# A change to a kernel

A Trainium2 kernel in Tile for eight cores. Each change is traced through the code before it is run; then its result is given, and at the end why.

## The inputs

From the reference program:

~~~python
kernel_name = 'mk_conv_seq_d2_conv_nhwc256_4ca787'
~~~

The reference program's inputs, by name, type and shape, before any split over the cores:

~~~text
x: bfloat16 [4, 64, 256, 256]
L0_conv_z: bfloat16 [1, 256, 33]
L0_conv_Xw1: bfloat16 [33, 64]
L0_conv_Xb1: bfloat16 [64]
L0_conv_Xw2: bfloat16 [64, 64]
L0_conv_Xb2: bfloat16 [64]
L0_conv_Xw3: bfloat16 [64, 64]
L0_conv_Xb3: bfloat16 [64]
L0_conv_Xwo: bfloat16 [64, 64]
L0_conv_Xfreq: bfloat16 [1, 64]
L0_conv_Yw1: bfloat16 [33, 64]
L0_conv_Yb1: bfloat16 [64]
L0_conv_Yw2: bfloat16 [64, 64]
L0_conv_Yb2: bfloat16 [64]
L0_conv_Yw3: bfloat16 [64, 64]
L0_conv_Yb3: bfloat16 [64]
L0_conv_Ywo: bfloat16 [64, 64]
L0_conv_Yfreq: bfloat16 [1, 64]
L0_conv_bias: bfloat16 [64]
L1_conv_weights: bfloat16 [64, 256, 256]
L1_conv_gamma: bfloat16 [64]
L1_conv_beta: bfloat16 [64]
~~~

## The kernel

This version passes the check below.

~~~python
import math
import numpy as np
from concourse import bass, mybir
from concourse.kernels.custom_comms.operand import get_peer_info
from concourse.libnrt import ArmIdentity
BF = mybir.dt.bfloat16
F32 = mybir.dt.float32
I32 = mybir.dt.int32
ALU = mybir.AluOpType
ACT = mybir.ActivationFunctionType
E = mybir.EngineType
NCH = 8
NB = 4
SLOTS = 1
C8 = ("core_a", "core_b", "hbm")
TWO_PI = 2.0 * math.pi
def input_shard_spec():
    return {
        "x": (None, C8, None, None),
        "L0_conv_Xwo": (None, C8),
        "L0_conv_Ywo": (None, C8),
        "L0_conv_bias": (C8,),
        "L1_conv_weights": (C8, None, None),
        "L1_conv_gamma": (C8,),
        "L1_conv_beta": (C8,),
    }
def _decay_table():
    t = np.linspace(0.0, 1.0, 256).astype(np.float32)
    hi, lo = math.log(0.01) / 0.3, math.log(0.01) / 1.5
    deltas = np.linspace(lo, hi, 64).astype(np.float32)
    dec = np.exp(-t[None, :] * np.abs(deltas)[:, None]).astype(np.float32)
    return np.concatenate([dec / 512.0, dec], axis=1).astype(np.float32)
def _cores():
    return {ArmIdentity(k, n=128).logical: ArmIdentity(k, n=128).pa for k in range(128)}
def kernel(tc, ins, outs):
    nc = tc.nc
    out = outs[0]
    x = ins["x"]
    ap = lambda h: h[(slice(None),) * len(h.shape)]
    inp = lambda n: ap(ins["L0_conv_" + n])
    pa_of = _cores()
    pid = nc.gpsimd.partition_id()
    dec_dram = nc.inline_tensor(_decay_table(), name="decay_table")
    import contextlib
    with contextlib.ExitStack() as st:
        const = st.enter_context(tc.sbuf_pool(name="const", bufs=1))
        work = st.enter_context(tc.sbuf_pool(name="work", bufs=3))
        pa = st.enter_context(tc.psum_pool(name="pa", bufs=2))
        py = st.enter_context(tc.psum_pool(name="py", bufs=4))
        pg = st.enter_context(tc.psum_pool(name="pg", bufs=1))
        pm = st.enter_context(tc.psum_pool(name="pm", bufs=1))
        st.enter_context(tc.manual_schedule(engines={E.PE, E.DVE, E.Activation, E.Pool, E.SP}))
        T = lambda shape, dt, name: const.tile(shape, dt, name=name)
        rcv = [[T([128, NB, 2, 256], BF, f"rcv{r}_{k}") for k in range(SLOTS)] for r in range(1, 8)]
        xs = [T([128, NB, 2, 256], BF, f"x{c}") for c in range(NCH)]
        zs = T([128, 2, 33], BF, "zs")
        w1 = T([33, 128], BF, "w1")
        w2 = T([128, 128], BF, "w2")
        w3 = T([128, 128], BF, "w3")
        wo = T([128, 2, 8], BF, "wo")
        freq = T([128, 1], BF, "freq")
        brow = T([1, 3, 128], BF, "brow")
        onesr = T([1, 128], BF, "onesr")
        dec = T([8, 2, 256], F32, "dec")
        chv = T([128, 3, NCH], BF, "chv")
        chf = T([128, 4, NCH], F32, "chf")
        ident = T([128, 128], BF, "ident")
        junk = T([128, 256], BF, "junk")
        mark = T([1, 64], BF, "mark")
        ones = T([128, 128], F32, "ones")
        epst = T([128, 1], F32, "epst")
        dummy = T([128, 1], F32, "dummy")
        g = T([8, 2, 384], BF, "g")
        wraw = T([128, NCH, 2, 256], BF, "wraw")
        toe = T([128, NCH, 2, 256], BF, "toe")
        wt = T([128, NCH, 2, 256], BF, "wt")
        bi = T([128, NCH, 128], BF, "bi")
        W = ins["L1_conv_weights"]
        def load_x(c, i, eng=nc.sync):
            eng.dma_start(out=xs[c][:, :, i, :], in_=x[:, c, i * 128:(i + 1) * 128, :].rearrange("b p d -> p b d"))
        def load_w(c, eng=nc.sync):
            eng.dma_start(out=wraw[:, c], in_=W[c].rearrange("(h p) t -> p h t", p=128))
        col = lambda n: inp(n).rearrange("(p o) -> p o", o=1)
        row = lambda n: inp(n).rearrange("(o p) -> o p", o=1)
        def load_b(i, v, eng=nc.sync):
            eng.dma_start(out=brow[:, i, v * 64:(v + 1) * 64], in_=row("XY"[v] + f"b{i + 1}"))
        nc.vector.memset(ident[:], 0.0)
        nc.vector.memset(epst[:], 1e-5)
        nc.vector.memset(w2[:], 0.0)
        nc.vector.memset(onesr[:], 1.0)
        nc.vector.memset(junk[:], 0.0)
        nc.vector.memset(w3[:], 0.0)
        nc.vector.memset(wo[:], 0.0)
        nc.vector.memset(g[:, :, 0:128], 0.0)
        nc.vector.memset(ones[:], 1.0 / (NB * 256 * 256))
        nc.gpsimd.affine_select(out=ident[:], in_=ident[:], compare_op=ALU.not_equal, fill=1.0, base=0,
                                pattern=[[-1, 128]], channel_multiplier=1)
        nc.gpsimd.dma_start(out=freq[0:64, :], in_=inp("Xfreq")[0].rearrange("(p o) -> p o", o=1))
        nc.gpsimd.dma_start(out=freq[64:128, :], in_=inp("Yfreq")[0].rearrange("(p o) -> p o", o=1))
        load_b(1, 0, nc.gpsimd)
        load_b(1, 1, nc.gpsimd)
        load_x(0, 1, nc.gpsimd)
        load_b(2, 0, nc.gpsimd)
        load_b(2, 1, nc.gpsimd)
        load_x(1, 1, nc.gpsimd)
        def load_v(i, n):
            v = inp(n) if i == 0 else ap(ins["L1_conv_" + n])
            nc.gpsimd.dma_start(out=chv[:, i, :], in_=bass.AP(v.tensor, v.offset, [[0, 128], [1, NCH]]))
        load_v(0, "bias")
        nc.gpsimd.dma_start(out=dec[:], in_=dec_dram[bass.ds(pid * 8, 8), :])
        load_x(2, 0, nc.gpsimd)
        load_v(1, "gamma")
        load_v(2, "beta")
        nc.scalar.dma_start(out=w1[:, 64:128], in_=inp("Yw1"))
        nc.scalar.activation(out=dummy[:], in_=epst[:], func=ACT.Sin)
        nc.sync.dma_start(out=zs[:], in_=inp("z")[0].rearrange("(j p) e -> p j e", p=128))
        nc.sync.dma_start(out=w1[:, 0:64], in_=inp("Xw1"))
        load_b(0, 0)
        load_b(0, 1)
        load_x(0, 0)
        nc.sync.dma_start(out=w2[0:64, 0:64], in_=inp("Xw2"))
        nc.sync.dma_start(out=w2[64:128, 64:128], in_=inp("Yw2"))
        load_x(1, 0)
        nc.sync.dma_start(out=w3[64:128, 64:128], in_=inp("Yw3"))
        nc.sync.dma_start(out=w3[0:64, 0:64], in_=inp("Xw3"))
        load_x(2, 1)
        nc.sync.dma_start(out=wo[0:64, 0, :], in_=inp("Xwo"))
        nc.sync.dma_start(out=wo[64:128, 1, :], in_=inp("Ywo"))
        load_w(0)
        load_w(1)
        load_x(3, 0)
        load_w(2)
        wtile = pg.tile([128, 256], F32, name="gr")
        def warm(k, n=256):
            for _ in range(k):
                nc.tensor.matmul(wtile[:, 0:n], lhsT=ident[:], rhs=junk[:, 0:n], start=True, stop=True)
        fs = T([128, 1], F32, "fs")
        hh = []
        warm(1)
        for j in range(2):
            zp = pa.tile([33, 128], BF, name="u_ps")
            nc.tensor.transpose(zp[:], zs[:, j, :], ident[:])
            t = T([33, 128], BF, f"zT{j}")
            nc.vector.tensor_copy(out=t[:], in_=zp[:])
            hh.append(t)
        warm(2)
        nc.vector.tensor_scalar(out=fs[:], in0=freq[:], scalar1=1.0 / TWO_PI, scalar2=None, op0=ALU.mult)
        pools = ((pa, "u_ps"), (py, "y_ps"), (pa, "u_ps"))
        pre = lambda i: [pools[i][0].tile([128, 128], F32, name=pools[i][1]) for _ in range(2)]
        def bias_mm(ps, i):
            for j in range(2):
                nc.tensor.matmul(ps[j][:], lhsT=brow[:, i, :], rhs=onesr[:], start=(i > 0), stop=(i == 0))
        ps = nxt = pre(0)
        for i, w in enumerate((w1, w2, w3)):
            for j in range(2):
                nc.tensor.matmul(ps[j][:], lhsT=w[:], rhs=hh[j][:], start=(i == 0), stop=(i > 0))
            if i == 0:
                bias_mm(ps, 0)
            if i < 2:
                nxt = pre(i + 1)
                bias_mm(nxt, i + 1)
            else:
                warm(3)
            rnd = [work.tile([128, 128], I32, name=f"rnd{j}") for j in range(2)]
            nc.vector.tensor_scalar(out=rnd[0][:], in0=ps[0][:], scalar1=fs[:], scalar2=None, op0=ALU.mult)
            nc.scalar.activation(out=rnd[1][:], in_=ps[1][:], func=ACT.Identity, scale=fs[:])
            hh = []
            for j in range(2):
                f = work.tile([128, 128], F32, name=f"fr{j}")
                nc.vector.scalar_tensor_tensor(out=f[:], in0=ps[j][:], scalar=fs[:], in1=rnd[j][:], op0=ALU.mult, op1=ALU.subtract)
                t = T([128, 128], BF, f"h{i}{j}")
                nc.scalar.activation(out=t[:], in_=f[:], func=ACT.Sin, scale=TWO_PI)
                hh.append(t)
            ps = nxt
        gps = [[py.tile([8, 128], F32, name="y_ps") for _ in range(2)] for _ in range(2)]
        for j in range(2):
            for v in range(2):
                nc.tensor.matmul(gps[v][j][:], lhsT=wo[:, v, :], rhs=hh[j][:], start=True, stop=True)
        nc.scalar.activation(out=dummy[:], in_=epst[:], func=ACT.Abs_reciprocal_sqrt)
        def bias_diag(c):
            nc.vector.tensor_scalar(out=bi[:, c, :], in0=ident[:], scalar1=chf[:, 0, c:c + 1], scalar2=None, op0=ALU.mult)
        def load_toe(c, v, eng):
            src = g[c:c + 1, v, 128:384]
            eng.dma_start(out=toe[:, c, v, :], in_=bass.AP(src.tensor, src.offset, [list(src.ap[0]), [-1, 128], [1, 256]]))
        nc.vector.tensor_scalar(out=bi[:, 0, :], in0=ident[:], scalar1=chv[:, 0, 0:1], scalar2=None, op0=ALU.mult)
        for v in range(2):
            for j in range(2):
                sl = slice(j * 128, (j + 1) * 128)
                nc.vector.tensor_tensor(out=g[:, v, 128 + j * 128:256 + j * 128], in0=gps[v][j][:], in1=dec[:, v, sl], op=ALU.mult)
            load_toe(0, v, (nc.sync, nc.gpsimd)[v])
        nc.vector.tensor_copy(out=chf[:, 0:3, :], in_=chv[:])
        nc.vector.tensor_scalar(out=chf[:, 3, :], in0=chv[:, 1, :], scalar1=2.0, scalar2=None, op0=ALU.mult)
        bias_diag(1)
        bias_diag(2)
        for c in (1, 2, 3):
            for v in range(2):
                load_toe(c, v, nc.gpsimd)
        load_x(3, 1)
        for c in (4, 5, 6):
            load_w(c - 1)
            for i in range(2):
                load_x(c, i)
                load_toe(c, i, nc.sync)
        def wtrans(c):
            tp = pm.tile([128, 2, 256], BF, name="pmt")
            for s in range(2):
                for t in range(2):
                    nc.tensor.transpose(tp[:, t, s * 128:(s + 1) * 128], wraw[:, c, s, t * 128:(t + 1) * 128], ident[:])
            nc.scalar.activation(out=wt[:, c], in_=tp[:], func=ACT.Copy)
        S = {}
        def chan(c):
            if c not in S:
                S[c] = dict(x1=work.tile([128, NB, 2, 256], BF, name="x1"), s1=work.tile([128, NB * 2], F32, name="s1"),
                            red=work.tile([128, NB * 2], F32, name="red"), st=work.tile([128, 8], F32, name="st"))
            return S[c]
        def stage1(n, eng=None):
            c, b = divmod(n, NB)
            R, xb = toe[:, c, 0, :], xs[c][:, b]
            u_ps = pm.tile([128, 2, 256], F32, name="pmt") if n == 1 else pa.tile([128, 2, 256], F32, name="u_ps")
            for m in range(2):
                nc.tensor.matmul(u_ps[:, m, :], lhsT=xb[:, 0, m * 128:(m + 1) * 128], rhs=R, start=True, stop=False)
                nc.tensor.matmul(u_ps[:, m, 128:256], lhsT=xb[:, 1, m * 128:(m + 1) * 128], rhs=R[:, 0:128], start=False, stop=True)
            ut = work.tile([128, 2, 256], BF, name="ut")
            if c == 0 or (b % 2 if eng is None else eng == "v"):
                nc.vector.tensor_copy(out=ut[:], in_=u_ps[:])
            else:
                nc.scalar.activation(out=ut[:], in_=u_ps[:], func=ACT.Copy)
            S["u", n] = ut
        def biasx(n):
            c, b = divmod(n, NB)
            y_ps = py.tile([128, 2, 256], F32, name="y_ps")
            nc.tensor.matmul(y_ps[:], lhsT=bi[:, c, :], rhs=xs[c][:, b], start=True, stop=False)
            S["y", n] = y_ps
        def stage2(n, eng="a"):
            c, b = divmod(n, NB)
            if ("y", n) not in S:
                biasx(n)
            Q, ut, y_ps, d = toe[:, c, 1, :], S.pop(("u", n)), S["y", n], chan(c)
            for i in range(2):
                sl = slice(i * 128, (i + 1) * 128)
                nc.tensor.matmul(y_ps[:, i, :], lhsT=ut[:, 0, sl], rhs=Q, start=False, stop=False)
                nc.tensor.matmul(y_ps[:, i, 128:256], lhsT=ut[:, 1, sl], rhs=Q[:, 0:128], start=False, stop=(i == 1))
            for i in range(2):
                acc = d["s1"][:, 2 * b + i:2 * b + i + 1]
                if eng[i % len(eng)] == "a":
                    nc.scalar.activation(out=d["x1"][:, b, i, :], in_=y_ps[:, i, :], func=ACT.Identity, accum_out=acc)
                else:
                    nc.vector.tensor_scalar(out=d["x1"][:, b, i, :], in0=y_ps[:, i, :], scalar1=1.0, scalar2=0.0, op0=ALU.mult, op1=ALU.add, accum_out=acc)
        def stage3(n, g=True):
            c, b = divmod(n, NB)
            d = chan(c)
            x1 = d["x1"]
            v_ps = S.pop(("y", n))
            for t in range(2):
                for s in range(2):
                    nc.tensor.matmul(v_ps[:, s, :], lhsT=wt[:, c, t, s * 128:(s + 1) * 128], rhs=x1[:, b, t, :], start=(t == 0 and s == 0), stop=(t == 1 and s == 1))
            if g and b < NB - NSQ[c]:
                gram(n)
                if b == NB - 1 - NSQ[c]:
                    gram_sum(c)
            if b >= NB - NSQ[c]:
                square(n)
            for s in range(2):
                jk = work.tile([128, 256], BF, name="jk")
                nc.vector.scalar_tensor_tensor(out=jk[:], in0=v_ps[:, s, :], scalar=1.0 / 32.0, in1=x1[:, b, s, :], op0=ALU.mult, op1=ALU.mult,
                                               accum_out=d["red"][:, 2 * b + s:2 * b + s + 1])
        NSQ = [2, 2] + [1] * (NCH - 2)
        def gram(n):
            c, b = divmod(n, NB)
            d = chan(c)
            if b == 0:
                d["gr"] = pg.tile([128, 256], F32, name="gr")
            for i in range(2):
                for j in range(2):
                    blk = d["x1"][:, b, i, j * 128:(j + 1) * 128]
                    nc.tensor.matmul(d["gr"][:, 0:128], lhsT=blk, rhs=blk, start=(b == 0 and i == 0 and j == 0), stop=(b == NB - 1 - NSQ[c] and i == 1 and j == 1))
        def gram_sum(c):
            d = S[c]
            nc.vector.memset(d["st"][:, 2:3], 0.0)
            gj = work.tile([128, 128], F32, name="gj")
            nc.vector.scalar_tensor_tensor(out=gj[:], in0=d["gr"][:, 0:128], scalar=0.25, in1=ident[:], op0=ALU.mult, op1=ALU.mult,
                                           accum_out=d["st"][:, 1:2])
        def square(n):
            c, b = divmod(n, NB)
            d = S[c]
            if b < NB - 1:
                return
            sj = work.tile([128, 2 * NB], F32, name="sj")
            nc.scalar.activation(out=sj[:], in_=d["s1"][:], func=ACT.Copy, scale=-0.5, accum_out=d["st"][:, 0:1])
            sq = const.tile([128, 2, 2, 256], BF, name="sq") if c == 0 else S["sq"]
            S["sq"] = sq
            k = NSQ[c]
            nc.scalar.activation(out=sq[:, 0:k], in_=d["x1"][:, NB - k:NB], func=ACT.Square, scale=0.5, accum_out=d["st"][:, 3:4])
        def pre_sum(c):
            d = S[c]
            d["sp"] = pm.tile([128, 2], F32, name="pmt")
            for i in range(2):
                nc.tensor.matmul(d["sp"][:], lhsT=ones[:], rhs=d["st"][:, 2 * i:2 * i + 2], start=(i == 0), stop=False)
        def finish(c):
            d = S.pop(c)
            x1, s1, red, st4 = d["x1"], d["s1"], d["red"], d["st"]
            u = work.tile([128, 2 * NB], F32, name="su")
            w_ = work.tile([128, 2 * NB], F32, name="sw")
            nc.vector.scalar_tensor_tensor(out=u[:], in0=red[:], scalar=256.0, in1=s1[:], op0=ALU.mult, op1=ALU.add, accum_out=st4[:, 6:7])
            nc.vector.scalar_tensor_tensor(out=w_[:], in0=u[:], scalar=1.0, in1=red[:], op0=ALU.mult, op1=ALU.mult, accum_out=st4[:, 7:8])
            sp = d["sp"]
            nc.tensor.matmul(sp[:], lhsT=ones[:], rhs=st4[:, 6:8], start=False, stop=True)
            mv = work.tile([128, 4], F32, name="mv")
            nc.vector.tensor_scalar(out=mv[:, 0:1], in0=sp[:, 0:1], scalar1=sp[:, 0:1], scalar2=sp[:, 1:2], op0=ALU.mult, op1=ALU.subtract)
            nc.scalar.activation(out=mv[:, 1:2], in_=mv[:, 0:1], func=ACT.Abs_reciprocal_sqrt, scale=-4.0, bias=epst[:])
            nc.scalar.activation(out=mv[:, 2:3], in_=mv[:, 1:2], func=ACT.Identity, scale=chf[:, 1, c:c + 1])
            tg = work.tile([128, 2 * NB], F32, name="tg")
            rb = work.tile([128, 2 * NB], F32, name="rb")
            nc.vector.tensor_scalar(out=tg[:], in0=red[:], scalar1=sp[:, 0:1], scalar2=chf[:, 3, c:c + 1], op0=ALU.subtract, op1=ALU.mult)
            nc.vector.tensor_scalar(out=rb[:], in0=tg[:], scalar1=mv[:, 1:2], scalar2=chf[:, 2, c:c + 1], op0=ALU.mult, op1=ALU.add)
            return d, mv, rb
        def affine(c, d, mv, rb):
            x1 = d["x1"]
            for b in range(NB):
                for i in range(2):
                    q = 2 * b + i
                    if (b, i) in ((0, 1), (2, 0), (3, 1))[:3 if c == 0 else 2]:
                        nc.scalar.activation(out=xs[c][:, b, i, :], in_=x1[:, b, i, :], func=ACT.Identity, scale=mv[:, 2:3], bias=rb[:, q:q + 1])
                    else:
                        nc.vector.tensor_scalar(out=xs[c][:, b, i, :], in0=x1[:, b, i, :], scalar1=mv[:, 2:3], scalar2=rb[:, q:q + 1], op0=ALU.mult, op1=ALU.add)
        N = NCH * NB
        wtrans(0)
        d0 = chan(0)
        half = lambda t: [t[0][:], t[1][:]]
        y0 = half([py.tile([128, 256], F32, name="y_ps"), pg.tile([128, 256], F32, name="gr")])
        for i in range(2):
            nc.tensor.matmul(y0[i], lhsT=bi[:, 0, :], rhs=xs[0][:, 0, i, :], start=True, stop=False)
        biasx(1)
        biasx(2)
        wtrans(1)
        biasx(3)
        def u_mm(dst, n, m):
            R, xb = toe[:, 0, 0, :], xs[0][:, n]
            nc.tensor.matmul(dst, lhsT=xb[:, 0, m * 128:(m + 1) * 128], rhs=R, start=True, stop=False)
            nc.tensor.matmul(dst[:, 128:256], lhsT=xb[:, 1, m * 128:(m + 1) * 128], rhs=R[:, 0:128], start=False, stop=True)
        u0 = half([pa.tile([128, 256], F32, name="u_ps") for _ in range(2)])
        for m in range(2):
            u_mm(u0[m], 0, m)
        ut = work.tile([128, 2, 256], BF, name="ut")
        nc.vector.tensor_copy(out=ut[:, 0, :], in_=u0[0])
        nc.scalar.activation(out=ut[:, 1, :], in_=u0[1], func=ACT.Copy)
        stage1(1)
        U = {2: pa.tile([128, 2, 256], F32, name="u_ps")}
        u_mm(U[2][:, 0, :], 2, 0)
        Q = toe[:, 0, 1, :]
        for i in range(2):
            sl = slice(i * 128, (i + 1) * 128)
            nc.tensor.matmul(y0[i], lhsT=ut[:, 0, sl], rhs=Q, start=False, stop=False)
            nc.tensor.matmul(y0[i][:, 128:256], lhsT=ut[:, 1, sl], rhs=Q[:, 0:128], start=False, stop=True)
        nc.scalar.activation(out=d0["x1"][:, 0, 0, :], in_=y0[0], func=ACT.Identity, accum_out=d0["s1"][:, 0:1])
        nc.vector.tensor_scalar(out=d0["x1"][:, 0, 1, :], in0=y0[1], scalar1=1.0, scalar2=0.0, op0=ALU.mult, op1=ALU.add, accum_out=d0["s1"][:, 1:2])
        u_mm(U[2][:, 1, :], 2, 1)
        S["u", 2] = work.tile([128, 2, 256], BF, name="ut")
        nc.scalar.activation(out=S["u", 2][:], in_=U[2][:], func=ACT.Copy)
        stage1(3)
        stage2(1)
        for t in range(2):
            for s in range(2):
                nc.tensor.matmul(y0[s], lhsT=wt[:, 0, t, s * 128:(s + 1) * 128], rhs=d0["x1"][:, 0, t, :], start=(t == 0), stop=(t == 1))
        for s in range(2):
            jk = work.tile([128, 256], BF, name="jk")
            nc.vector.scalar_tensor_tensor(out=jk[:], in0=y0[s], scalar=1.0 / 32.0, in1=d0["x1"][:, 0, s, :], op0=ALU.mult, op1=ALU.mult,
                                           accum_out=d0["red"][:, s:s + 1])
        stage2(2, "av")
        stage2(3)
        stage3(1, False)
        gram(0)
        stage3(2, False)
        gram(1)
        gram_sum(0)
        stage3(3)
        stage1(4)
        pre_sum(0)
        stage1(5, "a")
        biasx(4)
        affine(0, *finish(0))
        for arm in tc.SwitchCoreId(n=128, engines=[E.SP]):
            src = onesr[0:1, 0:64] if arm.logical % 8 == 0 else xs[0][0:1, 3, 1, 64:128]
            nc.sync.dma_start(out=mark[:], in_=src)
            for i in range(2):
                load_x(7, i)
                load_toe(7, i, nc.sync)
            load_w(6)
            load_w(7)
        stage2(4, "v")
        biasx(5)
        stage2(5)
        stage1(6, "v")
        stage1(7, "a")
        biasx(6)
        biasx(7)
        stage3(4)
        stage2(6)
        stage2(7)
        stage3(5)
        stage3(6)
        stage3(7)
        stage1(8, "a")
        stage2(8)
        pre_sum(1)
        stage1(9, "a")
        affine(1, *finish(1))
        wtrans(2)
        for n in range(2 * NB, N):
            c, b = divmod(n, NB)
            if n + 2 < N:
                stage1(n + 2)
            if n + 1 < N:
                stage2(n + 1)
            stage3(n)
            if b == 1 and c + 1 < NCH:
                wtrans(c + 1)
                bias_diag(c + 1)
            if b == NB - 1:
                pre_sum(c)
                affine(c, *finish(c))
        def store(ch, t, bs=slice(0, NB)):
            for i in range(2):
                nc.sync.dma_start(out=out[bs, ch, i * 128:(i + 1) * 128, :].rearrange("b p d -> p b d"), in_=t[:, bs, i, :])
        def store_image(ch, t, b):
            nc.sync.dma_start(out=out[b, ch].rearrange("(i p) d -> p i d", p=128), in_=t[:, b])
        NS = 7 * SLOTS
        NC_ = NS + 1
        ORDER = (1, 2, 4, 3, 5, 6, 7)
        with tc.collective(replica_groups=[list(range(8))], shared_outs=[t[:] for q in rcv for t in q], sems=NC_ + 2) as cc:
            def rsem(r, k):
                return cc.sems[(r - 1) * SLOTS + k % SLOTS]
            def pieces(r, k):
                if k == 0 and r == ORDER[0]:
                    return [(cc.sems[NC_], slice(0, 1)), (cc.sems[NC_ + 1], slice(1, 2)), (rsem(r, k), slice(2, 4))]
                if k == 0 and r == ORDER[1]:
                    return [(rsem(r, k), slice(0, 1)), (rsem(r, k), slice(1, 2)), (rsem(r, k), slice(2, 4))]
                return [(rsem(r, k), slice(0, NB))]
            for arm in tc.SwitchCoreId(n=128, engines=[E.Pool, E.SP]):
                rank = arm.logical % 8
                chip = arm.logical - rank
                if rank == 0:
                    cc.wait_entry_barrier(synchronizes=[])
                    seq = [(r, k) for k in range(NCH) for r in (0,) + ORDER]
                    for k in range(1, NCH):
                        i = seq.index((0, k))
                        seq[i - 1], seq[i] = seq[i], seq[i - 1]
                    for r, k in seq:
                        if r == 0 and k == 0:
                            store_image(k, xs[k], 0)
                            store(k, xs[k], slice(1, NB))
                        elif r == 0:
                            store(k, xs[k])
                        else:
                            src = pa_of[chip + r]
                            n = bin(get_peer_info(src, arm.pa).peer_dma_mask).count("1")
                            slot = rcv[r - 1][k % SLOTS]
                            parts = pieces(r, k)
                            if len({id(sem) for sem, _ in parts}) == 1:
                                n *= len(parts)
                                parts = [(parts[0][0], slice(0, NB))]
                            for sem, bs in parts:
                                cc.wait_inc(sem, n, acquire=[slot[:, bs]])
                                if bs.stop - bs.start == 1:
                                    store_image(NCH * r + k, slot, bs.start)
                                else:
                                    store(NCH * r + k, slot, bs)
                            if k + SLOTS < NCH:
                                back = get_peer_info(arm.pa, src)
                                cc.remote_sem_update(cc.sems[NS], pid=src.pnc, routing_id=src.rid,
                                                     dma_engine_mask=back.peer_dma_mask & -back.peer_dma_mask, release=[slot[:]])
                else:
                    dst = pa_of[chip]
                    info = get_peer_info(arm.pa, dst)
                    def send(sem, slot, t, bs):
                        cc.remote_dma(slot[:, bs], t[:, bs], remote_sem=sem, pid=dst.pnc, routing_id=dst.rid, dma_engine_mask=info.peer_dma_mask)
                    for k in range(NCH):
                        slot = rcv[rank - 1][k % SLOTS]
                        if k >= SLOTS:
                            cc.wait_inc(cc.sems[NS], 1, block_collective=True)
                        if k < SLOTS:
                            place = max(0, ORDER.index(rank) - 2 * (k == 0))
                            last = xs[k][:, 3, 1, 0:1]
                            for _ in range(place):
                                nc.gpsimd.tensor_copy(out=last, in_=last)
                        for sem, bs in pieces(rank, k):
                            send(sem, slot, xs[k], bs)
~~~

## The check

Each version is built for the chip and then run in the instruction-level simulator with its race detector on. The run must end, and the outputs must be finite and agree with the reference within bounds. A version can fail by a data race, a semaphore race, a deadlock, NaN or inf, wrong values, a read of memory that it has not written, or a refusal by the build. The simulator fills memory that was never written with NaN and refuses most reads of bytes that still belong to an earlier tile. Tile gives a tile its slot at its first write; tiles of one tag take their slots in the order in which the code first writes them, while other ready work may be reordered; a deadlock over slots is found when the kernel is built.

## Change 1, to the kernel above

~~~diff
--- before.py
+++ after.py
@@ -278,6 +278,10 @@
             d = S[c]
             nc.vector.memset(d["st"][:, 2:3], 0.0)
             gj = work.tile([128, 128], F32, name="gj")
+            if c == 0:
+                nc.gpsimd.tensor_tensor(out=gj[:], in0=d["gr"][:, 0:128], in1=ident[:], op=ALU.mult)
+                d["gj"] = gj
+                return
             nc.vector.scalar_tensor_tensor(out=gj[:], in0=d["gr"][:, 0:128], scalar=0.25, in1=ident[:], op0=ALU.mult, op1=ALU.mult,
                                            accum_out=d["st"][:, 1:2])
         def square(n):
@@ -291,6 +295,8 @@
             S["sq"] = sq
             k = NSQ[c]
             nc.scalar.activation(out=sq[:, 0:k], in_=d["x1"][:, NB - k:NB], func=ACT.Square, scale=0.5, accum_out=d["st"][:, 3:4])
+            if "gj" in d:
+                nc.scalar.activation(out=d["gj"][:], in_=d["gj"][:], func=ACT.Copy, scale=0.25, accum_out=d["st"][:, 1:2])
         def pre_sum(c):
             d = S[c]
             d["sp"] = pm.tile([128, 2], F32, name="pmt")
@@ -375,10 +381,11 @@
         gram_sum(0)
         stage3(3)
         stage1(4)
+        stage1(5, "a")
         pre_sum(0)
-        stage1(5, "a")
+        done0 = finish(0)
         biasx(4)
-        affine(0, *finish(0))
+        affine(0, *done0)
         for arm in tc.SwitchCoreId(n=128, engines=[E.SP]):
             src = onesr[0:1, 0:64] if arm.logical % 8 == 0 else xs[0][0:1, 3, 1, 64:128]
             nc.sync.dma_start(out=mark[:], in_=src)
~~~

### Trace

1. The hunks in order.
 - Hunk 1, `gram_sum`: for `c == 0` the Vector `scalar_tensor_tensor` is replaced by `nc.gpsimd.tensor_tensor(out=gj[:], in0=d["gr"][:, 0:128], in1=ident[:], op=ALU.mult)`. It writes `gj` (work pool, tag "gj", [128,128] F32), reads `d["gr"]` and `ident`, and returns before `st[:, 1:2]` is written.
 - Hunk 2, `square`: if "gj" is in `d`, an in-place ScalarE Copy with scale 0.25 accumulates into `d["st"][:, 1:2]`.
 - Hunk 3, main body: `stage1(5, "a")` moves ahead of `pre_sum(0)`; `finish(0)` moves ahead of `biasx(4)`. Tags touched: "u_ps", "ut", "pmt", "y_ps", "su", "sw", "mv", "tg", "rb".

2. Where does the new GpSimd operand live? `gram` sets `d["gr"] = pg.tile([128, 256], F32, name="gr")` at b == 0, and `pg = st.enter_context(tc.psum_pool(name="pg", bufs=1))`. So `in0` is a PSUM tile, written by `nc.tensor.matmul(d["gr"][:, 0:128], ...)`. The instruction is issued on `nc.gpsimd`. The Trainium skill's PSUM page states that GpSimd has no PSUM read or write port and that any GpSimd operation with a PSUM operand fails the compiler's verifier.

3. Is that line reached? For channel 0 the calls are `gram(0)`, `gram(1)`, then the explicit `gram_sum(0)`. Inside it `c == 0` is true, so the branch is traced once, unconditionally. For c = 1 to 7 the old Vector line remains. No engine-agnostic call is involved: `nc.gpsimd` names the engine, so nothing can reroute it to Vector. The operand is therefore illegal on every schedule.

4. Do the other operands of that instruction hold? `ident` is BF16 in SBUF, `gj` is F32 in SBUF, shapes are all [128,128]. `ident` was produced by `affine_select` early. Only `in0` is at fault.

5. Would the values have agreed otherwise? The old line gives the sum of gr * 0.25 * ident into `st[:, 1:2]`. The new pair gives gr * ident, then scale 0.25 with a row sum into the same column. The arithmetic is equal. Who writes `st[:, 1:2]` before `pre_sum(0)` reads `st[:, 0:2]`? `square(3)` does: `stage3(3)` has b = 3, NSQ[0] = 2, so b >= 2 holds and `b < NB - 1` is false, and the new activation runs. `d["gj"]` was stored by `gram_sum(0)`, called before `stage3(3)`. Nothing is left unwritten.

6. Does `gj` outlive its slot? The work pool has bufs=3; the next "gj" tile is first written by `gram_sum(1)` during `stage3(5)`, after the channel 0 Copy. Three slots hold it in any case.

7. Does the moved `stage1(5, "a")` jam a PSUM slot? It takes "u_ps" from `pa` (bufs=2) while `stage1(4)` holds the other; both are evacuated into "ut" by ScalarE at once, since c = 1 and the engine is either "a" or b % 2 = 0. In "ut", tiles 3, 4 and 5 fill three slots; tile 3 was consumed in `stage2(3)` earlier, so at most two remain live. That closes.

8. Does `pre_sum(0)` after `stage1(5)` change "pmt" (bufs=1)? Earlier users are `wtrans(0)`, `wtrans(1)` and `stage1(1)`, all evacuated long before. `stage1(5)` uses `pa`, since `n == 1` is false. The next "pmt" user after `finish(0)` is `pre_sum(1)`, whose slot waits for the `tg` read of `sp`. No cycle appears.

9. Does `biasx(4)` after `finish(0)` wait on anything new? It takes "y_ps" from `py` (bufs=4); y tiles 1 to 3 were popped in stage3. Its operands `bi[:, 1, :]` and `xs[1]` were loaded earlier. `finish(0)` puts one matmul ahead of it on the PE queue, which waits for the Vector `su` and `sw` results; these depend on `red`, all written by stage3(0..3). PE merely idles; no loop of waits. `affine(0, *done0)` receives the same triple.

10. Weighing: the reorder and the split reduction are sound on the printed lines. The GpSimd read of a PSUM bank is certain and is met at build time, before any simulated instruction. The forecast is that the build refuses the kernel over `in0=d["gr"][:, 0:128]` on `nc.gpsimd`.

Verdict before the run: the build refuses it (chance of passing: 3 in 100).

### Result

The version was refused by the build.

~~~text
ValueError: I-425 (InstTensorTensor): ins[0], tensor 'gr_406', is in PSUM, which the Pool engine (nc.gpsimd) cannot read or write, and the compiler refuses it. Issue this instruction on nc.vector or nc.scalar, or give it a tensor in SBUF
~~~

## Trying a fix

Steps 2 and 3 already found this fault. The message's `ins[0]`, tensor `gr_406`, is `d["gr"][:, 0:128]` from `pg`, and its InstTensorTensor is the new `nc.gpsimd.tensor_tensor` for `c == 0`. A ScalarE copy into `gj` supplies an SBUF input and leaves the product on Pool.

~~~diff
--- before.py
+++ after.py
@@ -280,5 +280,6 @@
             gj = work.tile([128, 128], F32, name="gj")
             if c == 0:
-                nc.gpsimd.tensor_tensor(out=gj[:], in0=d["gr"][:, 0:128], in1=ident[:], op=ALU.mult)
+                nc.scalar.activation(out=gj[:], in_=d["gr"][:, 0:128], func=ACT.Copy)
+                nc.gpsimd.tensor_tensor(out=gj[:], in0=gj[:], in1=ident[:], op=ALU.mult)
                 d["gj"] = gj
                 return
~~~

Pool now reads only `gj` and `ident`, both in SBUF. The scale 0.25 still acts once, in `square(3)`. The new ScalarE copy waits only for `gram(1)`, which precedes `stage3(3)` on TensorE, so no circle of waits appears, and `gj` uses no further slot. The risks are the fp32 and bfloat16 operands together on Pool, and a fault in the moved `finish(0)` that the refusal hid. Both look small. Chance of passing: 89 in 100.

The patched version passed the check.

The run confirms the legal operands, the mixed types on Pool and the reordering together; the patched version was not run on a chip. The patch cures the fault and keeps the Pool product, but gives ScalarE one more instruction. "Waits only for `gram(1)`" is false: the copy also stands behind the activations of `stage2(3)` in ScalarE's queue. No other printed line needs mending.

## Why change 1 failed

GpSimd has no access to PSUM. The message states it, and the Trainium skill's PSUM page agrees. Before the change the same tile was read by `nc.vector.scalar_tensor_tensor`, and Vector may take one tensor input from PSUM; its second input, `ident`, is in SBUF, so that line was legal.

On a chip. The build refuses this version, so no program exists and nothing reaches a chip.

The trace in hindsight. The forecast was right. Step 2 decided it, by following `in0` back to the pool `pg`; step 3 showed that the branch is reached.

Step 9 is false where it says `red` is "all written by stage3(0..3)". There is no `stage3(0)`: image 0 gets its two columns from the inline loop with `accum_out=d0["red"][:, s:s + 1]`, and `stage3(1, False)`, `stage3(2, False)` and `stage3(3)` write the rest. The same step says that the operands `bi[:, 1, :]` and `xs[1]` were "loaded earlier"; `bias_diag(1)` computes the first on Vector. Neither alters the result.

The patched version keeps the reordering of `stage1(5, "a")`, `pre_sum(0)` and `finish(0)`, and also the split sum of step 5 with the `gj` tile of step 6. It passed with all of them in place, with one ScalarE copy added in front of the product.

To carry over. When a change moves an instruction to `nc.gpsimd`, trace each operand back to the pool that allocated it; one operand in a PSUM pool is enough for the build to refuse the kernel.
